# A change to a kernel

A Trainium2 kernel in raw Bass. Each change is traced through the code before it is run; then its result is given, and at the end why.

## The inputs

From the reference program:

~~~python
kernel_name = 'mk_cond_resid_d4_seqx_r4_e3e60c'
~~~

The reference program's inputs, by name, type and shape:

~~~text
x: float32 [8, 256, 1024]
itok_B_0_4: int32 [8]
condB_codebook: float32 [8]
itok_B_0_2: int32 [8]
itok_B_0_7: int32 [8]
L0_cond_weight: float32 [1024, 1024]
L0_cond_lora_A: float32 [5, 1024, 32]
L0_cond_lora_B_w: float32 [1024, 32]
L1_cond_weight: float32 [1024, 1024]
L1_cond_scale_log: float32 [1024, 8, 1]
L1_cond_lora_A: float32 [64, 1024]
L1_cond_lora_B: float32 [1024, 64]
L2_cond_W: float32 [1024, 1024]
L2_cond_lora_A: float32 [5, 1024, 32]
L2_cond_lora_B_w: float32 [1024, 32]
L3_cond_W: float32 [1024, 1024]
L3_cond_Wr: float32 [8, 1024]
L3_cond_A: float32 [8, 16, 1024]
L3_cond_B: float32 [8, 1024, 16]
~~~

## The kernel

This version passes the check below. Parts that the changes do not touch are left out, as marked.

~~~python
from contextlib import ExitStack
from math import factorial
import concourse.bass as bass
from concourse import mybir
ALU = mybir.AluOpType
ACT = mybir.ActivationFunctionType
AX = mybir.AxisListType
F32 = mybir.dt.float32
F32R = mybir.dt.float32r
I32 = mybir.dt.int32
U32 = mybir.dt.uint32
P = 128
# ... lines 13 to 18 left out
BANK = 512
class Chain:
    def __init__(self, eng, sem):
        self.eng, self.sem, self.n = eng, sem, 0
# ... lines 23 to 26 left out
def build(nc, x, lab0, codebook, lab2, lab7, W0, A0, B0, W1, scale_log, A1, B1, W2, A2, B2, W3, Wr, A3, B3, out):
    BATCH, SEQ, D = x.shape
    LABELS, _, R = A0.shape
    R1 = A1.shape[0]
    E, RE, _ = A3.shape
    ER = E * RE
    KT = D // P
    G1 = scale_log.shape[1]
    LEVELS = codebook.shape[0]
    TILES = BATCH * SEQ // P
    PER_BATCH = SEQ // P
    C_H, C_LOGIT, C_LOW2 = D, D + ER, D + ER + E
    C_ALL = C_LOW2 + LABELS * R
    NR = ER + E
    assert (D, PER_BATCH, D // G1, ER, KT, LEVELS, R1, R) == (1024, 2, P, P, 8, 8, 64, 32)
    C_A = D + R
    B2_PASS = KT - 1
# ... lines 44 to 50 stand in the diff
    STEPS = ("M1", "E1", "E2", "M2", "M4", "M6", "M5", "F11", "M7", "F21", "F22", "M3", "F12")
    LEFT = ("A12", "A11", "A21", "A22", "S3", "S2", "S1", "S4")
    LEFT_FIRST = ("A12", "A11", "A21", "A22", "S2", "S1", "S3", "S4")
    SUMS = ("S1", "S3", "S2", "S4")
    COPIES = ("M1", "M6", "M5", "M7")
    OUTS = ("C11", "C21", "C22", "C12")
    def count(b, names, name, ahead=0):
        return b * len(names) + (ahead * len(names) + names.index(name) + 1)
    def left_count(b, name, ahead=0):
        if isinstance(b, int) and b == 0 and not ahead:
            return LEFT_FIRST.index(name) + 1
        return count(b, LEFT, name, ahead)
    RIGHT = (("B11", 0), ("B11", 1), ("B11", 2), ("B11", 3), ("B21", 0), ("B21", 1), ("T4", 0), ("T4", 1), ("B21", 2),
             ("B21", 3), ("T4", 2), ("T4", 3), ("T2", 0), ("T2", 1), ("T2", 2), ("T2", 3),
             ("T1", 0), ("T1", 1), ("T1", 2), ("T1", 3), ("B22", 0), ("B22", 1), ("B22", 2), ("B22", 3))
    def right_count(op, k):
        return RIGHT.index((op, k)) + 1
    def sum_count(op, k):
        return 2 * k + ("T1", "T2").index(op) + 1
# ... lines 70 to 86 left out
    def nth(names, name, p=0):
        return names.index((name, p)) + 1
# ... lines 89 to 95 left out
    with ExitStack() as ctx:
        def sb(name, shape, dt=F32):
            return ctx.enter_context(nc.sbuf_tensor(name, shape, dt))
        def sem(name):
            return ctx.enter_context(nc.semaphore(name))
        ident = sb("ident", [P, P])
        book = sb("book", [P, LEVELS])
        steps = sb("steps", [P, LEVELS])
# ... lines 104 to 113 left out
        def place(name, at, shape, dt=F32):
# ... lines 115 to 118 left out
        T_LO = 42240
# ... lines 120 to 124 left out
        ldelta = [place("ldelta0", T_LO + 37120, [P, D]), place("ldelta1", 196608, [P, D])]
        g, g_lo = place("g", 84480, [P, KT, C_LOW2]), place("g_lo", 84480, [P, KT, C_LOW2], F32R)
        scale, rscale = place("scale", 200704, [P, KT, G1]), place("rscale", 200960, [P, KT, G1])
        exp_t, exp_n = place("exp_t", 201216, [P, 2, KT, G1]), place("exp_n", 201728, [P, KT, G1], I32)
# ... lines 129 to 132 left out
        qtmp = place("qtmp", 133888, [P, KT, P])
# ... lines 134 to 137 left out
        a_t = place("a_t", 162816, [P, KT, C_A])
# ... lines 139 to 181 left out
        HALVES = (slice(0, HD // 2), slice(HD // 2, HD))
# ... lines 183 to 190 left out
        at_row = [slice(HD + 128 * n, HD + 128 * (n + 1)) for n in range(4)]
# ... lines 192 to 203 left out
        def row(n, rows=slice(0, P), width=D):
            return a_t[rows, n, 0:width]
        a3_st, b1_st, b2_st, a1_st = row(6), row(5), row(4, width=KT * R), row(3)
        wr_st, wr_tr = place("wr_st", 37120, [P, KT, Q]), place("wr_tr", 37120 + 4 * KT * Q, [P, KT, Q])
        b1_raw = b1_st[:, 0:KT * R1].rearrange("p (k r) -> p k r", k=KT)
        b2_raw = b2_st.rearrange("p (k r) -> p k r", k=KT)
        acc = ctx.enter_context(nc.psum_tensor("acc", [P, 2, 3 * BANK], F32))
        aux = ctx.enter_context(nc.psum_tensor("aux", [P, 2 * BANK], F32))
        BANKS = {"X": acc[:, 0, 0:BANK], "E1": acc[:, 0, BANK:BANK + 2 * E_W], "Y": acc[:, 0, 2 * BANK:3 * BANK],
                 "W": acc[:, 1, 0:BANK], "Z": acc[:, 1, BANK:2 * BANK], "E2": acc[:, 1, 2 * BANK:2 * BANK + 2 * E_W]}
        E_BANK = (BANKS["E1"], BANKS["E2"])
# ... lines 215 to 244 left out
        h_used = sem("h_used")
        acc_done = sem("acc_done")
        acc_free = sem("acc_free")
        acc_part = sem("acc_part")
        w_eye, w0_eye = sem("w_eye"), sem("w0_eye")
        w_hi_done = sem("w_hi_done")
        w_split = sem("w_split")
        b2_hd, b2_done = sem("b2_hd"), sem("b2_done")
        u_hd, u_sum, u_done = sem("u_hd"), sem("u_sum"), sem("u_done")
        a1_zero, a1_hd, a1_done = sem("a1_zero"), sem("a1_hd"), sem("a1_done")
        b1_t, b1_hd, b1_done = sem("b1_t"), sem("b1_hd"), sem("b1_done")
        tables = sem("tables")
        ld_done = sem("ld_done")
        ld_ready = sem("ld_ready")
# ... lines 259 to 265 stand in the diff
        dve_chain = sem("dve_chain")
        b3_t, b3_hd, b3_done = sem("b3_t"), sem("b3_hd"), sem("b3_done")
        bp_part = sem("bp_part")
        bp_added = sem("bp_added")
        vb_hd, vb_done, vb_zero = sem("vb_hd"), sem("vb_done"), sem("vb_zero")
        zeroed, eyed = sem("zeroed"), sem("eyed")
        table_hd, table_split = sem("table_hd"), sem("table_split")
        c_step, c_hd, c_split, c_sum = sem("c_step"), sem("c_hd"), sem("c_split"), sem("c_sum")
        c_t_sum, c_right_hd, c_right_split = sem("c_t_sum"), sem("c_right_hd"), sem("c_right_split")
        c_copied, c_added = sem("c_copied"), sem("c_added")
        t_sum, t3_sum, t4_sum, last_sum = sem("t_sum"), sem("t3_sum"), sem("t4_sum"), sem("last_sum")
        r_hd, r_split = sem("r_hd"), sem("r_split")
        t3_hd, t3_split = sem("t3_hd"), sem("t3_split")
        e_hd, e_split = sem("e_hd"), sem("e_split")
# ... lines 280 to 293 left out
        E_FIRST, SEL_FIRST = 2, 2
        w1_rows = nc.dram_tensor("w1_rows", [KT, P, D], F32).ap()
        x_rows = x.rearrange("b s d -> (b s) d")
        out_rows = out.rearrange("b s d -> (b s) d")
        def slices(w):
            return w.rearrange("(k p) i -> p k i", p=P)
        def table_count(stage, k):
            return KT * stage + k + 1
        def wait_used(eng, p, k):
            if k < KT - 1:
                eng.wait_ge(h_used, (KT - 1) * p + k + 1)
            else:
                eng.wait_ge(acc_done, p + 1)
        def a_block(m, ks=slice(0, KT)):
# ... lines 308 to 313 stand in the diff
                     "A21": (HALF + p, FIRST), "S3": (HALF + p, FIRST), "D22": (HALF + p, FIRST),
                     "A22": (HALF + p, SECOND), "S1": (HALF + p, SECOND)}[name]
            return a_block(m, ks)
        def c_left(name, p):
            slot = C_LEFT.index((name, p)) % 4
            return ring_hi[:, slot], ring_lo[:, slot]
        def pair_schedule(eng, pair):
            pair(0, True, True)
            with eng.Fori(1, BATCH - 1) as b:
                pair(b, False, True)
            pair(BATCH - 1, False, False)
        a3_tiles = [(k, min(KT, k + 3)) for k in range(0, KT, 3)]
        def w3_at(k):
            return acc[:, 1, 0:D] if k % 2 else aux[:, :]
# ... lines 328 to 331 left out
        def _(sp):
# ... lines 333 to 336 left out
            def load_w1(n):
                sp.dma_start(row(n), W1[n * P:(n + 1) * P, :]).then_inc(w1_in[n], 16)
            for k in range(KT):
# ... lines 340 to 342 left out
                if k == 1:
                    sp.dma_start(w_st[:, 0, 2:KT], slices(W2)[:, 2:KT, 0:P]).then_inc(w_in[0], 16)
                    sp.wait_ge(wr_clear, 1)
                    for a in range(QUARTERS):
                        sp.dma_start(wr_st[a * Q:a * Q + E],
                                     Wr.rearrange("e (k a q) -> a e k q", a=QUARTERS, q=Q)[a]).then_inc(wr_in, 16)
                if k == 3:
                    sp.dma_start(a3_st, A3.rearrange("e r d -> (e r) d")).then_inc(a3_in, 16)
                if k == 6:
                    sp.dma_start(row(3, slice(0, R1)), A1).then_inc(a1_in, 16)
            load_w2(1)
            sp.dma_start(b1_raw, B1.rearrange("(k p) r -> p k r", p=P)).then_inc(lora_in, 16)
            sp.dma_start(book[:], codebook.rearrange("(a c) -> a c", a=1).to_broadcast([P, LEVELS])).then_inc(tables_in, 16)
            sp.dma_start(scale[:], scale_log.rearrange("(k p) g a -> p k (g a)", p=P)).then_inc(tables_in, 16)
# ... lines 357 to 378 left out
            def rows_away(n):
                sp.wait_ge(w1e_done, n + 1)
                for c in range(QUARTERS):
                    sp.dma_start(w1_rows[n].rearrange("(a r) (c f) -> c r a f", r=Q, c=QUARTERS)[c],
                                 row(n, slice(c * Q, (c + 1) * Q)).rearrange("r (a f) -> r a f", a=QUARTERS)
                                 ).then_inc(rows_out[n], 16)
            def rows_back(n):
                sp.wait_ge(rows_out[n], 16 * QUARTERS)
                if n == 0:
                    sp.wait_ge(w_split, splits(KT - 2))
                else:
                    sp.wait_ge(w1_t, 2 * n)
                sp.dma_start(wq[:], w1_rows[n]).then_inc(wq_in, 16)
            rows_away(0)
            rows_back(0)
            rows_away(1)
            rows_away(2)
            rows_away(3)
            rows_back(1)
            for k in range(KT):
# ... lines 399 to 411 stand in the diff
            rows_away(7)
            rows_back(6)
            rows_back(7)
            def load_x(row, dst=x_st, landed=x_in):
                for a in range(QUARTERS):
                    f0 = a * (D // QUARTERS)
                    sp.dma_start(dst[a * Q:(a + 1) * Q].rearrange("r (c f) -> r c f", c=QUARTERS),
                                 x_rows[bass.ds(row, P), f0:f0 + D // QUARTERS].rearrange("(c r) f -> r c f", r=Q)
                                 ).then_inc(landed, 16)
            def store(b, name, c=slice(0, HD), after=0):
                rows, c0 = b * (2 * P) + (0, P)[name[1] == "2"], (0, HD)[name[2] == "2"]
                sp.wait_ge(out_ready, count(b, OUTS, name) + after)
                sp.dma_start(out_rows[bass.ds(rows, P), c0 + c.start:c0 + c.stop],
                             parts[PART_OF[name]][:, c]).then_inc(out_done[PART_OF[name]], 16)
# ... lines 426 to 431 left out
            for l in range(LABELS):
                for a in range(QUARTERS):
                    sp.dma_start(a0_raw[a * Q:(a + 1) * Q, :, l * R:(l + 1) * R],
                                 A0[l].rearrange("(a k q) r -> a q k r", a=QUARTERS, q=Q)[a]).then_inc(a0_in, 16)
# ... lines 436 to 459 left out
        def _(pool):
            def add_eye(tile, m):
                return pool.tensor_tensor(tile[:, m, :], tile[:, m, :], ident[:], ALU.add)
# ... lines 463 to 476 left out
            def eye_delta(n):
                pool.wait_ge(v_ready, n + 1)
                at = ldelta[n % 2][:, n * P:(n + 1) * P]
                pool.tensor_tensor(at, at, ident[:], ALU.add).then_inc(ld_eye, 1)
            def eye_w0(k):
                pool.wait_ge(w0_in[k], 32)
                at = w0_raw[:, k, k * P:(k + 1) * P]
                pool.tensor_tensor(at, at, ident[:], ALU.add).then_inc(w0_eye, 1)
# ... lines 485 to 503 left out
            def select(c, label_, src, c0, ks):
                pool.tensor_copy(sel_raw[:, ks, c:c + R], src[:, ks, bass.ds(label_ * R + c0, R)]).then_inc(sel_ready, 1)
            def select_both(l0, l2, ks=slice(0, KT)):
                select(0, l0, a0_raw, 0, ks)
                select(R, l2, ce, NR, ks)
# ... lines 509 to 516 left out
            def left_sums(b):
                pool.wait_ge(l_split, count(b, LEFT, "A22"))
                pool.sem_inc(room_seen, 1)
                left_sum("S1", "A21", "A22", ALU.add)
# ... lines 521 to 529 left out
            for p in range(HALF):
                pool.wait_ge(c_split, nth(C_LEFT, "A22", p))
                c_left_sum("S1", "A21", "A22", p, ALU.add)
# ... lines 533 to 537 left out
            for p in range(HALF):
                pool.wait_ge(c_split, nth(C_LEFT, "S3", p))
                c_left_sum("D22", "S2", "S3", p, ALU.add)
# ... lines 541 to 543 left out
            pool.wait_ge(a0_in, 16 * LABELS * QUARTERS)
# ... lines 545 to 551 left out
            for n, rows in enumerate((slice(0, 2 * R), slice(2 * R, P))):
# ... lines 553 to 569 left out
        def _(act):
# ... lines 571 to 595 left out
                    act.wait_ge(wr_t, 1)
                    act.copy(hg_hi[:, :, C_LOGIT:C_LOW2], wr_tr[:, :, 0:E]).then_inc(wr_hd, 1)
                if k == 6:
                    act.wait_ge(a1_in, 16)
                    act.copy(a_hi[0:R1], a1_st[0:R1]).then_inc(a1_hd, 1)
            w2_high(1)
            act.wait_ge(a1_hd, 1)
            act.copy(a_hi[R1:2 * R1], a_hi[0:R1].bitcast(F32)).then_inc(a1_hd, 1)
            act.wait_ge(b1_t, 1)
            act.mul(bst[0:R1], aux[0:R1, :], 0.5).then_inc(b1_hd, 1)
            act.wait_ge(small_in, 64)
            act.mul(bs[:, :, 0:R], b2_raw, 0.5).then_inc(b2_hd, 1)
            def copy_delta(n):
                act.wait_ge(ld_done, n + 1)
# ... lines 610 to 620 stand in the diff
                for gr in range(G1):
                    at = a_t[:, n, gr * P:(gr + 1) * P]
                    act.activation(at, at, ACT.Copy, scale=rscale[:, n, gr:gr + 1]).then_inc(n_ready, 1)
            def evacuate(dst, slot, row0, rows, width):
                parts = thirds(width)
                part = parts[0][1]
                banks = acc[row0:row0 + rows, slot, :].rearrange("p (n c) -> p n c", n=3)
                even = 3 if width == 3 * part else 2
                last = act.copy(dst[:, 0:even * part].rearrange("p (n c) -> p n c", n=even), banks[:, 0:even, 0:part])
                if even == 2:
                    last.then_inc(acc_part, 1)
                    last = act.copy(dst[:, 2 * part:width], banks[:, 2, 0:width - 2 * part])
                last.then_inc(acc_free, 1)
            def w2_step(t):
                act.wait_ge(acc_done, pass_of(t - 2) + 1)
                w2_high(t)
            def w1_high(n):
                act.wait_ge(w1_t, 2 * (n + 1))
                act.wait_ge(acc_done, pass_of(KT + n - 2) + 1)
                w_high(n, wt[:])
            def out_g(m):
                p = pass_of(m)
                act.wait_ge(acc_done, p + 1)
                evacuate(g[:, m, :], p % 2, 0, P, C_LOW2)
            def out_a(n):
                p = pass_of(KT + n)
                act.wait_ge(acc_done, p + 1)
                evacuate(a_t[:, n, :], p % 2, 0, P, C_A)
            def w0_high(k):
                act.wait_ge(w0_eye, k + 1)
                wait_used(act, KT, k)
                act.copy(hg_hi[:, k, 0:C_A], w0_raw[:, k, 0:C_A]).then_inc(split_hi, 1)
            out_g(0)
# ... lines 654 to 730 stand in the diff
            out_a(5)
            out_a(6)
            def c_left_high(name, p):
                at = C_LEFT.index((name, p))
                if at >= 4:
                    before, q_ = C_LEFT[at - 4]
                    act.wait_ge(c_step, nth(C_STEPS, C_LAST_USE[before], q_))
                if name[0] != "A":
                    act.wait_ge(c_sum, nth(C_SUMS, name, p))
                act.copy(quartered(c_left(name, p)[0]), c_raw(name, p)).then_inc(c_hd, 1)
            def next_left_high(at):
                c_left_high(*C_LEFT[at])
            def table_high(kind, k):
                end = 2048 * (k + 1) if kind == "m" else 16384 + 4 * C_W * (k + 1)
# ... lines 745 to 749 left out
            def c_copy(dst, n, name, p, after, cols=slice(0, HD)):
# ... lines 751 to 774 left out
            for p in range(HALF):
                c_copy(c12[:, p], C_X[p], "M1", p, "M1")
                next_left_high(4 * p + 4)
                if p == 0:
                    act.wait_ge(table_split, len(C_TABLES))
                    act.mul(ub[:, :, 0:R], a_t[:, :, D:C_A], 0.5).then_inc(u_hd, 1)
                    act.mul(ub[:, FIRST, 2 * R:3 * R], a_t[:, FIRST, D:C_A], -0.5).then_inc(u_hd, 1)
                    act.wait_ge(u_sum, 1)
                    act.mul(ub[:, SECOND, 2 * R:3 * R], a_t[:, SECOND, D:C_A], 0.5).then_inc(u_hd, 1)
# ... lines 784 to 793 left out
                c_copy(ce[:, p, :], C_E1[p], "E1", p, "E1b", slice(0, C_W))
                next_left_high(4 * p + 6)
                next_left_high(4 * p + 7)
                c_copy(ce[:, HALF + p, :], C_E2[p], "E2", p, "E2b", slice(0, C_W))
# ... lines 798 to 802 left out
            def left_high(b, name, ahead=0):
                if name[0] == "A":
                    act.wait_ge(x_tr, b * 4 + (ahead * 4 + ("A11", "A12", "A21", "A22").index(name) + 1))
# ... lines 806 to 831 left out
            def others_high(ks):
                act.copy(e_all[:, ks, EH:E_W], ce[:, ks, 0:NR]).then_inc(e_hd, 1)
            def sel_high(ks=slice(0, KT)):
                act.copy(e_all[:, ks, 0:EH], sel_raw[:, ks, :]).then_inc(e_hd, 1)
            def vb_high(half):
                rows = slice(half * 2 * R, (half + 1) * 2 * R)
# ... lines 838 to 858 left out
            others_high(slice(0, KT))
# ... lines 860 to 993 left out
        def _(dve):
# ... lines 995 to 999 left out
            def w2_low(t):
                w_low(t, w_st[:, t % 2], t + 1)
# ... lines 1002 to 1005 left out
            for k in range(KT):
# ... lines 1007 to 1013 left out
                if k == 1:
                    w_low(0, w_st[:, 0, 2:KT], 1, w_lo[:, 0, 2:KT], w_hi[:, 0, 2:KT])
                    dve.wait_ge(wr_in, 16 * QUARTERS)
# ... lines 1017 to 1031 left out
            w2_low(1)
            dve.wait_ge(b1_hd, 1)
            dve.scalar_tensor_tensor(out=bst[R1:2 * R1], in0=aux[0:R1, :], scalar=0.5,
                                     in1=bst[0:R1].bitcast(F32), op0=ALU.mult, op1=ALU.subtract).then_inc(b1_done, 1)
            dve.wait_ge(tables_in, 32)
            link(dve.tensor_scalar(tmp8[:, 0:LEVELS], book[:], -1.0, None, ALU.mult))
            link(dve.tensor_tensor(tmp8[:, 0:LEVELS], tmp8[:, 0:LEVELS], book[:], ALU.max))
# ... lines 1039 to 1041 left out
            link(dve.tensor_scalar(book[:], book[:], tmp8[:, 10:11], None, ALU.mult))
            link(dve.tensor_tensor(thr[:, 0:7], book[:, 0:7], book[:, 1:8], ALU.add))
            link(dve.tensor_scalar(thr[:, 0:7], thr[:, 0:7], 0.5, None, ALU.mult))
            link(dve.tensor_tensor(steps[:, 0:7], book[:, 1:8], book[:, 0:7], ALU.subtract))
            def th(j):
                return thr[:, j:j + 1]
            link(dve.tensor_tensor(th(1), th(1), th(3), ALU.min))
            link(dve.tensor_tensor(th(5), th(5), th(3), ALU.max))
            link(dve.tensor_tensor(th(0), th(0), th(1), ALU.min))
            link(dve.tensor_tensor(th(6), th(6), th(5), ALU.max))
            link(dve.tensor_scalar(th(2), th(2), th(1), th(3), ALU.max, ALU.min))
            link(dve.tensor_scalar(th(4), th(4), th(3), th(5), ALU.max, ALU.min))
            xs, n_f, r_, p_ = scale[:], rscale[:], exp_t[:, 0], exp_t[:, 1]
            link(dve.tensor_scalar(xs, xs, EXP_LOW, EXP_HIGH, ALU.max, ALU.min))
            link(dve.tensor_scalar(n_f, xs, LOG2E, ROUND, ALU.mult, ALU.add))
            link(dve.tensor_scalar(n_f, n_f, ROUND, None, ALU.subtract))
            link(dve.scalar_tensor_tensor(out=r_, in0=n_f, scalar=-LN2_HIGH, in1=xs, op0=ALU.mult, op1=ALU.add))
            link(dve.scalar_tensor_tensor(out=r_, in0=n_f, scalar=-LN2_LOW, in1=r_, op0=ALU.mult, op1=ALU.add))
            link(dve.tensor_scalar(p_, r_, 1.0 / factorial(EXP_TERMS), None, ALU.mult))
            for d in range(EXP_TERMS - 1, 0, -1):
                link(dve.scalar_tensor_tensor(out=p_, in0=p_, scalar=1.0 / factorial(d), in1=r_,
                                              op0=ALU.add, op1=ALU.mult))
            link(dve.tensor_scalar(p_, p_, 1.0, None, ALU.add))
            link(dve.tensor_scalar(n_f, n_f, 127.0, float(1 << 23), ALU.add, ALU.mult))
            link(dve.tensor_copy(exp_n[:], n_f))
            link(dve.tensor_tensor(xs, p_, exp_n[:].bitcast(F32), ALU.mult))
            dve.reciprocal(rscale[:], xs).then_inc(tables, 1)
            def labels():
                dve.wait_ge(small_in, 64)
                nb = 2 * BATCH
                link(dve.tensor_copy(labf[:, 0:nb], labi[:]))
                link(dve.tensor_scalar(labf[:, nb:], labf[:, 0:nb], 0.0, float(LABELS), ALU.is_lt, ALU.mult))
                link(dve.tensor_tensor(labf[:, 0:nb], labf[:, 0:nb], labf[:, nb:], ALU.add))
                link(dve.tensor_scalar(labf[:, 0:nb], labf[:, 0:nb], 0.0, LABELS - 1.0, ALU.max, ALU.min))
                dve.tensor_copy(labu[:], labf[:, 0:nb]).then_inc(tables, 1)
                dve.wait_ge(made, 3)
                link(dve.tensor_copy(iota_f[:], iota_i[:]))
                link(dve.tensor_copy(lab7f[:], lab7i[:]))
                for b in range(BATCH):
                    last = dve.tensor_scalar(bias7[:, b, :], iota_f[:], lab7f[:, b:b + 1], 5.0, ALU.is_equal, ALU.mult)
                link(last)
            def split_b2():
# ... lines 1084 to 1124 stand in the diff
                for half in range(2):
                    ks = slice(half * HALF, (half + 1) * HALF)
                    dve.transpose(wt[:].rearrange("p k (c r) -> p c k r", r=Q)[:, :, ks].bitcast(U32),
                                  wq[:].rearrange("p (c k q) -> p c k q", c=QUARTERS, q=Q)[:, :, ks].bitcast(U32)
                                  ).then_inc(w1_t, 1)
            def add_delta(x):
                dve.wait_ge(w1_in[x], 16)
                dve.wait_ge(ld_ready, x + 1)
                dve.tensor_tensor(row(x), row(x), ldelta[x % 2][:], ALU.add).then_inc(v_ready, 1)
            def add_bp(rows, slot, psum_rows, width):
                for bank, (c0, c1) in enumerate(thirds(width)):
                    last = dve.tensor_tensor(bp[rows, c0:c1], acc[psum_rows, slot, bank * BANK:bank * BANK + c1 - c0],
                                             bp[rows, c0:c1], ALU.add)
                    if bank < 2:
                        last.then_inc(bp_part, 1)
                last.then_inc(bp_added, 1)
            def w1_low(n):
                w_low(n, wt[:], KT + n + 1)
            def w0_low(k):
                dve.wait_ge(split_hi, KT + k + 1)
                dve.tensor_tensor(hg_lo[:, k, 0:C_A], w0_raw[:, k, 0:C_A], hg_hi[:, k, 0:C_A].bitcast(F32),
                                  ALU.subtract).then_inc(h_ready, 1)
# ... lines 1147 to 1227 stand in the diff
            w1_low(7)
            def add_or_take(dst, a, b, op, sem_):
                dve.tensor_tensor(dst, a, b, op).then_inc(sem_, 1)
            def c_left_low(at):
                name, p = C_LEFT[at]
                hi, lo = c_left(name, p)
                dve.wait_ge(c_hd, at + 1)
                dve.tensor_tensor(quartered(lo), c_raw(name, p), quartered(hi).bitcast(F32), ALU.subtract).then_inc(c_split, 1)
            def table_low(kind, k):
                dve.wait_ge(table_hd, C_TABLES.index((kind, k)) + 1)
                dst, src_, high = {"m": (m_lo[:, k], c_block(("B11", "B21")[k // HALF], k % HALF), m_hi[:, k]),
                                   "g": (x_lo[:, k, 0:NR], g[:, k, D:C_LOW2], x_hi[:, k, 0:NR]),
                                   "a": (x_lo[:, k, NR:], a2_raw[:, k, :], x_hi[:, k, NR:])}[kind]
                dve.tensor_tensor(dst, src_, high.bitcast(F32), ALU.subtract).then_inc(table_split, 1)
# ... lines 1242 to 1252 left out
            def low_rank_low(ks, c, scalar, n):
                dve.wait_ge(u_hd, n)
                dve.scalar_tensor_tensor(out=ub[:, ks, c + R:c + 2 * R], in0=a_t[:, ks, D:C_A], scalar=scalar,
                                         in1=ub[:, ks, c:c + R].bitcast(F32), op0=ALU.mult,
                                         op1=ALU.subtract).then_inc(u_done, 1)
            def c_add(name, p, dst, n, step, other):
                dve.wait_ge(c_step, nth(C_STEPS, step, p))
                dve.wait_ge(c_copied, nth(C_COPIED, other, p))
                src_ = {"M1": c12, "U2": c12, "U3": c21}[other][:, p]
                add_or_take(dst[:, p], c_bank(n), src_, ALU.add, c_added)
            def add_low_rank(name):
                dve.wait_ge(c_copied, nth(C_COPIED, name))
                c0, c1 = C_V_COLS[name]
                add_or_take(bp[0:R, c0:c1], c_bank(C_V[name])[0:R, 0:c1 - c0], bp[0:R, c0:c1], ALU.add, c_added)
# ... lines 1267 to 1291 left out
            def others_low(ks, n):
                dve.wait_ge(e_hd, n)
                dve.tensor_tensor(e_all[:, ks, E_W + EH:], ce[:, ks, 0:NR], e_all[:, ks, EH:E_W].bitcast(F32),
                                  ALU.subtract).then_inc(e_split, 1)
            def sel_low(n, ks=slice(0, KT)):
                dve.wait_ge(e_hd, n)
                dve.tensor_tensor(e_all[:, ks, E_W:E_W + EH], sel_raw[:, ks, :], e_all[:, ks, 0:EH].bitcast(F32),
                                  ALU.subtract).then_inc(e_split, 1)
            def turn_block(h, src_):
                for half in range(2):
                    ks = slice(half * HALF, (half + 1) * HALF)
                    dve.transpose(xr[h].rearrange("p k (c r) -> p c k r", r=Q)[:, :, ks].bitcast(U32),
                                  src_[:].rearrange("p (c k q) -> p c k q", c=QUARTERS, q=Q)[:, :, ks].bitcast(U32)
                                  ).then_inc(x_tr, 1)
            def x_turn(b, h, ahead=0):
                dve.wait_ge(x_in, b * (32 * QUARTERS) + 16 * QUARTERS * (2 * ahead + h))
# ... lines 1308 to 1319 left out
            low_rank_low(slice(0, KT), 0, 0.5, 1)
            dve.wait_ge(u_done, 1)
            add_or_take(a_t[:, SECOND, D:C_A], a_t[:, SECOND, D:C_A], a_t[:, FIRST, D:C_A], ALU.add, u_sum)
# ... lines 1323 to 1354 left out
            for n in range(8):
# ... lines 1356 to 1358 left out
                if n == 5:
                    dve.wait_ge(x_first_in, 16 * QUARTERS)
# ... lines 1361 to 1368 left out
            for lead in (R, 3 * R):
                rows = slice(lead, lead + R)
# ... lines 1371 to 1373 left out
            for half in range(2):
                dve.wait_ge(b3_hd, half + 1)
                cols = slice(half * HD, (half + 1) * HD)
                dve.tensor_tensor(b3_lo[:, cols], aux[:, cols], b3_hi[half][:].bitcast(F32),
                                  ALU.subtract).then_inc(b3_done, 1)
            for n, (name, p) in enumerate(by_turns("M5", "M3")):
# ... lines 1380 to 1386 left out
                if n == 5:
                    others_low(slice(0, KT), 1)
# ... lines 1389 to 1417 left out
            def pair(b, first, ahead):
                def done(name):
                    dve.wait_ge(step_done, count(b, STEPS, name))
                def v_copy(h):
                    dve.wait_ge(second_copied, b * 2 + (h + 1))
                    sums = (w.unsqueeze(1).to_broadcast([P, 2, 2 * R]) for w in (E_BANK[h][:, 0:EH], hl[h][:, 0:EH]))
                    dve.tensor_tensor(v_sb[:], *sums, ALU.add).then_inc(v_out, 1)
# ... lines 1425 to 1441 left out
                def best_two(h):
# ... lines 1443 to 1447 left out
                    link(dve.tensor_tensor(hl[h][:, EH:], E_BANK[h][:, EH:E_W], hl[h][:, EH:], ALU.add))
                    link(dve.tensor_tensor(lg, hl[h][:, EH + ER:], bias7[:, b, :], ALU.add))
# ... lines 1450 to 1454 left out
                def gated(h):
                    dve.wait_ge(e_ready, b * 2 + (h + 1))
                    link(dve.tensor_scalar(gate[:, 26:27], gate[:, 24:25], 1.0, 0.5, ALU.add, ALU.mult))
                    link(dve.reciprocal(gate[:, 27:28], gate[:, 26:27]))
                    link(dve.tensor_scalar(gate[:, 28:29], gate[:, 27:28], gate[:, 24:25], None, ALU.mult))
                    link(dve.tensor_scalar(g0, iota_f[:], idx[:, 0:1], gate[:, 27:28], ALU.is_equal, ALU.mult))
                    link(dve.tensor_scalar(g1, iota_f[:], idx[:, 1:2], gate[:, 28:29], ALU.is_equal, ALU.mult))
                    link(dve.tensor_tensor(g0, g0, g1, ALU.add))
                    if h == 1:
                        dve.wait_ge(g_tr, b * 2 + 1)
                    dve.tensor_tensor(hg[:], hl[h][:, EH:EH + ER].rearrange("p (e r) -> p e r", e=E),
                                      g0.unsqueeze(2).to_broadcast([P, E, RE]), ALU.mult).then_inc(hg_ready, 1)
                def out(name, bank, step, copied, c=slice(0, HD)):
                    done(step)
                    dve.wait_ge(part_copied, count(b, COPIES, copied))
                    part = parts[PART_OF[name]][:, c]
                    dve.tensor_tensor(part, BANKS[bank][:, c], part, ALU.add).then_inc(out_ready, 1)
# ... lines 1472 to 1475 left out
                if first:
# ... lines 1477 to 1505 left out
                    dve.wait_ge(l_split, LEFT.index("S4") + 1)
# ... lines 1507 to 1553 left out
                add_or_take(c12, c12, parts[PART_OF["M5"]][:], ALU.add, last_sum)
# ... lines 1555 to 1561 left out
        def _(pe):
# ... lines 1563 to 1565 left out
            def tile_of(stage, k, at, slot, pairs, banks=(0, 1, 2), low=None):
                pe.wait_ge(h_ready, table_count(stage, k))
                for n, (a, b) in enumerate(pairs):
                    if n == 2 and low is not None:
                        pe.wait_ge(w_split, low)
                    for bank in banks:
                        c0, c1 = thirds(WIDTHS[stage])[bank]
                        last = pe.matmul(acc[0:a.shape[-1], slot, bank * BANK:bank * BANK + c1 - c0],
                                         a[:, k, :], b[:, k, c0:c1], start=(at == 0 and n == 0),
                                         stop=(at == KT - 1 and n == len(pairs) - 1), skip_group_check=True)
                if 2 in banks:
                    last.then_inc(h_used if at < KT - 1 else acc_done, 1)
# ... lines 1578 to 1582 left out
            def turn_w3(k):
# ... lines 1584 to 1586 left out
                for n in [n for n in range(KT) if n != k] + [k]:
                    if n == k:
                        pe.wait_ge(w3_eye, k + 1)
                    last = turn_tile(w3_at(k)[:, n * P:(n + 1) * P], g[:, n, k * P:(k + 1) * P])
                last.then_inc(w3_t, 1)
# ... lines 1592 to 1609 left out
            def turn_a3(tiles):
                for bank in tiles:
                    k0, k1 = a3_tiles[bank]
                    for k in range(k0, k1):
                        last = turn_tile(a3_at(bank, k0, k1)[:, k - k0, 0:ER], a3_st[:, k * P:(k + 1) * P])
                last.then_inc(a3_t, 1)
# ... lines 1616 to 1638 left out
            def turn_b1():
                pe.wait_ge(lora_in, 16)
                pe.wait_ge(h_ready, KT)
                for n in range(KT):
                    last = pe.transpose(aux[0:R1, n * P:(n + 1) * P], b1_raw[:, n], ident[:])
                last.then_inc(b1_t, 1)
            def delta(n):
                if n == 0:
                    pe.wait_ge(b1_done, 1)
                    pe.wait_ge(a1_zero, 1)
                    pe.wait_ge(a1_done, 1)
                    pe.wait_ge(a1_hd, 2)
                else:
                    pe.wait_ge(ld_ready, n)
                for a, first in ((a_hi, True), (a_lo, False)):
                    for bank in range(2):
                        cols = slice(bank * BANK, (bank + 1) * BANK)
                        last = pe.matmul(aux[:, cols], bst[:, n * P:(n + 1) * P], a[:, cols], start=first, stop=not first,
# ... lines 1657 to 1663 stand in the diff
                    pe.wait_ge(w_hi_done, t + 1)
                else:
                    pe.wait_ge(w_split, splits(t))
                pe.wait_ge(acc_free, p + 1)
                for k in range(KT):
                    if (p, k) == B1_AT:
                        turn_b1()
                    if (p, k) in DELTA_AT:
                        delta(DELTA_AT[p, k])
                    tile_of(stage, k, k, p % 2, three_pairs(stage, t % 2), low=splits(t) if (p, k) == (1, 0) else None)
            for p in range(1, 2 * KT + 1):
                if p in DELTA_FIRST:
                    delta(DELTA_FIRST[p])
                if p == B2_PASS:
# ... lines 1678 to 1680 left out
                    continue
# ... lines 1682 to 1684 left out
            def three(dst, a, b, start=False, stop=False):
                (ah, al), (bh, bl) = a, b
                for n, (p, q) in enumerate(((ah, bh), (ah, bl), (al, bh))):
                    last = pe.matmul(dst, p, q, start=start and n == 0, stop=stop and n == 2, skip_group_check=True)
                return last
# ... lines 1690 to 1693 left out
            def c_product(n, name, p, op, step, start=False):
                pe.wait_ge(c_split, nth(C_LEFT, name, p))
                hi, lo = c_left(name, p)
                for k in range(HALF):
                    if op in ("B11", "B21"):
                        if p == 0:
                            pe.wait_ge(table_split, C_TABLES.index(("m", k if op == "B11" else HALF + k)) + 1)
                    elif p == 0:
                        pe.wait_ge(c_right_split, nth(C_RIGHT, op, k))
                    last = three(c_bank(n), (hi[:, k, :], lo[:, k, :]), (c_right_hi(op, k), c_right_lo(op, k)),
                                 start=start and k == 0)
                last.then_inc(c_step, 1)
            def c_others(n, name, p, half):
                pe.wait_ge(c_split, nth(C_LEFT, name, p))
                hi, lo = c_left(name, p)
                for k in range(HALF):
                    at = half * HALF + k
                    if p == 0:
                        pe.wait_ge(table_split, C_TABLES.index(("a", at)) + 1)
                    last = three(c_bank(n)[:, 0:C_W], (hi[:, k, :], lo[:, k, :]), (x_hi[:, at], x_lo[:, at]),
                                 start=at == 0)
                last.then_inc(c_step, 1)
            def low_rank(n, step, c, parts_of):
                for at, (k, hi, lo) in enumerate(parts_of):
# ... lines 1718 to 1720 left out
                    last = pe.matmul(c_bank(n)[0:R, 0:width], ub[:, k, c:c + R], lo, start=False, stop=at == KT - 1,
                                     skip_group_check=True)
                last.then_inc(c_step, 1)
# ... lines 1724 to 1763 left out
            for k in range(KT):
                last = turn_tile(aux[:, k * P:(k + 1) * P], b3_raw[:, k].rearrange("p e r -> p (e r)"))
            last.then_inc(b3_t, 1)
# ... lines 1767 to 1781 left out
            def pair(b, first, ahead):
                def product(bank, name, op, ks, start=False, c=slice(0, HD)):
                    slot = SLOT[name]
                    for k in ks:
# ... lines 1786 to 1789 left out
                        last = three(BANKS[bank][:, c], (left_hi[:, slot, k, :], left_lo[:, slot, k, :]),
                                     (right_hi(op, k)[:, c], right_lo(op, k)[:, c]), start=start and k == 0)
                    return last
                def others(h, ks):
                    for k in ks:
# ... lines 1795 to 1799 left out
                        last = pe.matmul(E_BANK[h][:, 0:E_W], left_lo[:, slot, k % HALF, :], e_all[:, k, 0:E_W],
                                         start=False, stop=False, skip_group_check=True)
                    return last
                def finish(bank, h, half, c=slice(0, HD)):
                    cols, at = slice(half * HD + c.start, half * HD + c.stop), BANKS[bank][:, c]
# ... lines 1805 to 1836 left out
                def wait_out(name):
                    if not first:
                        pe.wait_ge(out_ready, b * len(OUTS) + (OUTS.index(name) + 1 - len(OUTS)))
# ... lines 1840 to 1928 left out
~~~

## The check

Each version is built for the chip and then run in the instruction-level simulator with its race detector on. The run must end, and the outputs must be finite and agree with the reference within bounds. A version can fail by a data race, a semaphore race, a deadlock, NaN or inf, wrong values, a read of memory that it has not written, or a refusal by the build. The simulator fills memory that was never written with NaN and refuses most reads of bytes that still belong to an earlier tile. The race detector takes semaphore waits and drains, with what follows from them, as order. Queue order serves between TensorE's matmuls and transposes, except in the row-tile case below; on another engine it does not order a compute instruction's write after an earlier compute instruction's read, whatever the distance. It also counts as data races, when nothing orders them, two engines on one PSUM bank and 32-partition quadrant, reads included; two matmuls from different row tiles of one tiling mode into one bank and quadrant; and two Pool instructions in which different Q7 cores both read or both write the same 16 partitions, the cores being counted from each operand's start partition. A wait on an engine's compute instruction covers its earlier compute instructions. Most reads of SBUF or PSUM bytes last written under another tensor's name are refused, padding included.

## Change 1, to the kernel above

~~~diff
--- before.py
+++ after.py
@@ -44,7 +44,6 @@
     HALF = KT // 2
     HD = D // 2
     Q = 32
-    NEST = (6, 5, 4, 3)
     QUARTERS = P // Q
     EH, E_W = 2 * R, 2 * R + NR
     C_W = NR + LABELS * R
@@ -259,7 +258,7 @@
         ld_eye = sem("ld_eye")
         v_ready = sem("v_ready")
         n_ready = sem("n_ready")
-        dq_step, dq_added = sem("dq_step"), sem("dq_added")
+        dq_ready, scaled = sem("dq_ready"), sem("scaled")
         w1e_done = sem("w1e_done")
         rows_out, wq_in = [sem(f"rows_out{n}") for n in range(KT)], sem("wq_in")
         w1_t = sem("w1_t")
@@ -308,6 +307,8 @@
             return a_t[:, ks, 0:D].rearrange("p k (a f) -> p k a f", a=QUARTERS)[:, :, :, bass.ds(m * Q, Q)]
         def quartered(w):
             return w.rearrange("p k (a q) -> p k a q", a=QUARTERS)
+        def sums(n):
+            return (q, qtmp)[n % 2]
         FIRST, SECOND = slice(0, HALF), slice(HALF, KT)
         def c_raw(name, p):
             m, ks = {"A11": (p, FIRST), "S2": (p, FIRST), "A12": (p, SECOND), "S4": (p, SECOND),
@@ -399,13 +400,13 @@
                 wait_used(sp, KT, k)
                 sp.dma_start(w0_raw[:, k, 0:D], W0[k * P:(k + 1) * P, :]).then_inc(w0_in[k], 16)
                 sp.dma_start(w0_raw[:, k, D:C_A], B0[k * P:(k + 1) * P, :]).then_inc(w0_in[k], 16)
+            rows_back(2)
             rows_away(4)
-            rows_back(2)
+            rows_back(3)
             rows_away(5)
-            rows_back(3)
             rows_back(4)
+            rows_back(5)
             rows_away(6)
-            rows_back(5)
             sp.wait_ge(ld_done, KT)
             for l in range(LABELS):
                 sp.dma_start(a2_raw[:, :, l * R:(l + 1) * R], A2[l].rearrange("(k p) r -> p k r", p=P)).then_inc(a2_in, 16)
@@ -610,11 +611,12 @@
                 if n >= 2:
                     act.wait_ge(w1e_done, n - 1)
                 act.copy(ldelta[n % 2][:], aux[:, :]).then_inc(ld_ready, 1)
-            def raise_(n, j):
-                for h in range(2):
-                    ks = slice(h * HALF, (h + 1) * HALF)
-                    act.wait_ge(dq_step, 2 * (n * len(NEST) + NEST.index(j)) + h + 1)
-                    act.add(q[:, ks], q[:, ks], steps[:, j - 1:j]).then_inc(dq_added, 1)
+            def scale_up(n):
+                act.wait_ge(dq_ready, n + 1)
+                at = row(n).rearrange("p (a k q) -> p k a q", a=QUARTERS, q=Q)
+                for k in range(KT):
+                    act.activation(at[:, k], sums(n)[:, k].rearrange("p (a q) -> p a q", a=QUARTERS), ACT.Copy,
+                                   scale=scale[:, n, k:k + 1]).then_inc(scaled, 1)
             def normalise(n):
                 act.wait_ge(v_ready, n + 1)
                 act.wait_ge(tables, 1)
@@ -654,77 +656,56 @@
             w2_step(2)
             copy_delta(0)
             normalise(0)
-            raise_(0, 6)
             copy_delta(1)
-            raise_(0, 5)
             w2_step(3)
-            raise_(0, 4)
             out_g(1)
-            raise_(0, 3)
             normalise(1)
+            scale_up(0)
             w2_step(4)
-            raise_(1, 6)
             out_g(2)
-            raise_(1, 5)
-            raise_(1, 4)
-            raise_(1, 3)
             copy_delta(2)
             normalise(2)
             w2_step(5)
             out_g(3)
-            for j in NEST:
-                raise_(2, j)
+            scale_up(1)
             copy_delta(3)
-            normalise(3)
             w2_step(6)
             out_g(4)
-            for j in NEST:
-                raise_(3, j)
+            normalise(3)
+            scale_up(2)
             copy_delta(4)
-            normalise(4)
             w2_step(7)
             out_g(5)
-            for j in NEST:
-                raise_(4, j)
+            normalise(4)
+            scale_up(3)
+            out_g(6)
+            copy_delta(5)
             w1_high(0)
-            copy_delta(5)
-            out_g(6)
             normalise(5)
             act.wait_ge(acc_done, B2_PASS + 1)
             evacuate(bp[R:2 * R, :], B2_PASS % 2, 0, R, C_LOW2)
-            for k in range(3):
+            for k in range(6):
                 w0_high(k)
-            raise_(5, 6)
-            w0_high(3)
-            w0_high(4)
-            raise_(5, 5)
-            w0_high(5)
-            raise_(5, 4)
+            w1_high(1)
             w0_high(6)
             w0_high(7)
+            out_g(7)
+            scale_up(4)
             copy_delta(6)
-            w1_high(1)
-            out_g(7)
-            raise_(5, 3)
-            normalise(6)
-            raise_(6, 6)
-            raise_(6, 5)
-            copy_delta(7)
-            raise_(6, 4)
             w1_high(2)
             out_a(0)
-            raise_(6, 3)
-            normalise(7)
-            raise_(7, 6)
-            raise_(7, 5)
+            normalise(6)
+            scale_up(5)
+            copy_delta(7)
             w1_high(3)
             out_a(1)
-            raise_(7, 4)
-            raise_(7, 3)
+            normalise(7)
             w1_high(4)
             out_a(2)
+            scale_up(6)
             w1_high(5)
             out_a(3)
+            scale_up(7)
             w1_high(6)
             out_a(4)
             w1_high(7)
@@ -1084,41 +1065,28 @@
                 dve.wait_ge(b2_hd, 1)
                 dve.scalar_tensor_tensor(out=bs[:, :, R:], in0=b2_raw, scalar=0.5, in1=bs[:, :, 0:R].bitcast(F32),
                                          op0=ALU.mult, op1=ALU.subtract).then_inc(b2_done, 1)
-            def nest(x, *js):
+            def quantise(x, *js):
+                n = a_t[:, x, 0:D].rearrange("p (k i) -> p k i", k=KT)
                 for j in js:
-                    for h in range(2):
-                        ks = slice(h * HALF, (h + 1) * HALF)
-                        n = a_t[:, x, 0:D].rearrange("p (k i) -> p k i", k=KT)[:, ks]
-                        if j == NEST[0]:
-                            dve.wait_ge(n_ready, G1 * x + HALF * (h + 1))
-                            if x:
-                                dve.wait_ge(w1e_done, x)
-                            dve.tensor_scalar(q[:, ks], n, th(j), steps[:, j:j + 1], ALU.is_gt, ALU.mult).then_inc(dq_step, 1)
-                            continue
-                        dve.wait_ge(dq_added, 2 * (x * len(NEST) + NEST.index(j + 1)) + h + 1)
-                        step = dve.scalar_tensor_tensor(out=q[:, ks], in0=n, scalar=th(j), in1=q[:, ks],
-                                                        op0=ALU.is_gt, op1=ALU.mult)
-                        if j in NEST:
-                            step.then_inc(dq_step, 1)
-                        else:
-                            link(step)
-            def plain(x, j):
-                n = a_t[:, x, 0:D].rearrange("p (k i) -> p k i", k=KT)
-                link(dve.tensor_scalar(qtmp[:], n, th(j), steps[:, j:j + 1], ALU.is_gt, ALU.mult))
-                if j:
-                    link(dve.tensor_tensor(q[:], q[:], qtmp[:], ALU.add))
-                else:
-                    link(dve.scalar_tensor_tensor(out=q[:], in0=qtmp[:], scalar=book[:, 0:1], in1=q[:],
-                                                  op0=ALU.add, op1=ALU.add))
+                    if j == 0:
+                        dve.wait_ge(n_ready, G1 * (x + 1))
+                        link(dve.tensor_scalar(sums(x)[:], n, th(0), steps[:, 0:1], ALU.is_gt, ALU.mult))
+                        continue
+                    if j == 1 and x:
+                        dve.wait_ge(scaled, KT * x)
+                    link(dve.tensor_scalar(sums(x + 1)[:], n, th(j), steps[:, j:j + 1], ALU.is_gt, ALU.mult))
+                    if j < 6:
+                        link(dve.tensor_tensor(sums(x)[:], sums(x)[:], sums(x + 1)[:], ALU.add))
+                    else:
+                        dve.scalar_tensor_tensor(out=sums(x)[:], in0=sums(x + 1)[:], scalar=book[:, 0:1], in1=sums(x)[:],
+                                                 op0=ALU.add, op1=ALU.add).then_inc(dq_ready, 1)
+                        dve.wait_ge(dq_ready, x + 1)
             def finish_w1(x):
+                dve.wait_ge(scaled, KT * (x + 1))
                 dve.wait_ge(ld_eye, x + 1)
-                at = row(x).rearrange("p (a k q) -> p k a q", a=QUARTERS, q=Q)
-                for k in range(KT):
-                    last = dve.scalar_tensor_tensor(
-                        out=at[:, k], in0=q[:, k].rearrange("p (a q) -> p a q", a=QUARTERS), scalar=scale[:, x, k:k + 1],
-                        in1=ldelta[x % 2][:, k * P:(k + 1) * P].rearrange("p (a q) -> p a q", a=QUARTERS),
-                        op0=ALU.mult, op1=ALU.add)
-                last.then_inc(w1e_done, 1)
+                at = row(x).rearrange("p (a k q) -> p a k q", a=QUARTERS, q=Q)
+                change = ldelta[x % 2][:].rearrange("p (k a q) -> p a k q", a=QUARTERS, q=Q)
+                dve.tensor_tensor(at, at, change, ALU.add).then_inc(w1e_done, 1)
             def turn_w1(n):
                 dve.wait_ge(w_split, splits(KT + n - 1))
                 dve.wait_ge(wq_in, 16 * (n + 1))
@@ -1147,81 +1115,74 @@
             w2_low(2)
             split_b2()
             add_delta(0)
-            nest(0, 6, 5)
+            quantise(0, 0, 1, 2, 3)
             add_delta(1)
-            nest(0, 4, 3, 2)
-            plain(0, 1)
             w2_low(3)
-            plain(0, 0)
+            quantise(0, 4, 5, 6)
+            quantise(1, 0)
+            w2_low(4)
             finish_w1(0)
-            nest(1, 6, 5)
-            w2_low(4)
-            nest(1, 4, 3, 2)
+            quantise(1, 1, 2, 3)
             add_delta(2)
-            plain(1, 1)
+            quantise(1, 4, 5, 6)
+            quantise(2, 0)
             w2_low(5)
-            plain(1, 0)
             finish_w1(1)
-            nest(2, 6, 5, 4, 3, 2)
+            quantise(2, 1, 2, 3)
             add_delta(3)
             w2_low(6)
-            plain(2, 1)
-            plain(2, 0)
+            quantise(2, 4, 5, 6)
+            quantise(3, 0)
             finish_w1(2)
-            nest(3, 6, 5, 4, 3, 2)
+            quantise(3, 1, 2, 3)
             add_delta(4)
             w2_low(7)
-            plain(3, 1)
-            plain(3, 0)
+            quantise(3, 4, 5, 6)
+            quantise(4, 0)
+            turn_w1(0)
             finish_w1(3)
-            nest(4, 6, 5, 4)
-            turn_w1(0)
-            nest(4, 3, 2)
+            quantise(4, 1, 2, 3)
             add_delta(5)
             w1_low(0)
-            plain(4, 1)
-            turn_w1(1)
             dve.wait_ge(acc_free, 2 + B2_PASS + 1)
             dve.wait_ge(acc_part, B2_PASS + 1)
             add_bp(slice(R, 2 * R), B2_PASS % 2, slice(R, 2 * R), C_LOW2)
-            plain(4, 0)
+            turn_w1(1)
             w0_low(0)
-            finish_w1(4)
             w0_low(1)
+            quantise(4, 4)
             w0_low(2)
-            nest(5, 6)
             w0_low(3)
+            quantise(4, 5)
             w0_low(4)
-            nest(5, 5)
             w0_low(5)
-            nest(5, 4)
+            w1_low(1)
             w0_low(6)
             w0_low(7)
+            quantise(4, 6)
+            quantise(5, 0)
+            turn_w1(2)
+            finish_w1(4)
+            quantise(5, 1, 2, 3)
             add_delta(6)
-            nest(5, 3, 2)
-            w1_low(1)
-            plain(5, 1)
-            plain(5, 0)
+            w1_low(2)
+            quantise(5, 4, 5, 6)
+            quantise(6, 0)
+            turn_w1(3)
             finish_w1(5)
-            turn_w1(2)
-            nest(6, 6, 5, 4)
+            quantise(6, 1, 2, 3)
             add_delta(7)
-            w1_low(2)
-            nest(6, 3, 2)
-            turn_w1(3)
-            plain(6, 1)
-            plain(6, 0)
+            w1_low(3)
+            quantise(6, 4, 5, 6)
+            quantise(7, 0)
+            turn_w1(4)
             finish_w1(6)
-            nest(7, 6, 5, 4)
-            w1_low(3)
-            nest(7, 3, 2)
-            turn_w1(4)
-            plain(7, 1)
-            plain(7, 0)
-            finish_w1(7)
+            quantise(7, 1, 2, 3)
             w1_low(4)
             turn_w1(5)
+            quantise(7, 4, 5, 6)
             w1_low(5)
+            finish_w1(7)
             turn_w1(6)
             w1_low(6)
             turn_w1(7)
@@ -1657,7 +1618,7 @@
                                          skip_group_check=True)
                 last.then_inc(ld_done, 1)
             DELTA_FIRST = {3: 2, 7: 5}
-            DELTA_AT = {(1, 3): 0, (1, 6): 1, (4, 2): 3, (5, 6): 4, (8, 2): 6, (9, 5): 7}
+            DELTA_AT = {(1, 3): 0, (1, 6): 1, (4, 0): 3, (5, 3): 4, (9, 6): 6, (11, 0): 7}
             B1_AT = (1, 0)
             def one_pass(stage, p, t):
                 if p == 1:
~~~

### Trace

1. The hunks in order.
 - `NEST` goes.
 - `dq_step, dq_added` become `dq_ready, scaled`.
 - `sums(n)` picks `q` or `qtmp` by parity.
 - SP: `rows_back(2)`, `rows_back(3)` and `rows_back(5)` move ahead of `rows_away(4)`, `(5)` and `(6)`.
 - ACT: `raise_` becomes `scale_up`, which reads `sums(n)` and `scale` and writes `row(n)`; the ACT order changes.
 - DVE: `nest`/`plain` become `quantise`; `finish_w1` becomes one `tensor_tensor`; the DVE order changes.
 - PE: `DELTA_AT` moves deltas 3, 4, 6 and 7.

2. Names. `v_copy` has `sums = (...)`; is the new function shadowed? That assignment is local to `v_copy`, and `scale_up` and `quantise` see the outer function. The printed uses of `NEST`, `dq_step` and `dq_added` are all removed. The semaphore count is unchanged and nothing is allocated.

3. Operands of `scale_up`: the output `at[:, k]` is [128, 4, 32] with step 256, the input is contiguous, and the scale is a [128, 1] fp32 operand. `normalise` already uses that form; the Trainium skill allows ScalarE a per-partition pointer scale. `finish_w1` uses a `tensor_tensor` over p a k q, with steps 256, 32, 1 for `at` and 32, 128, 1 for `change`. `c_left_low` already gives `tensor_tensor` three unmergeable free dims through `a_block`, so the rank is legal. Input and output are the same pattern, so the in-place add is safe.

4. Values. The sum is book[0] plus steps_j for every j with n > th_j, j = 0..6: seven terms, each once. j=0 initialises `sums(x)`, 1..5 add, 6 adds `book[:, 0:1]`. The sum is scaled by `scale[:, n, k]` into layout (a k q), then `ldelta` viewed as (k a q) is added; element (k, a, q) meets its partner. This is the old formula up to rounding.

5. Buffers. Does the scratch of x+1 overwrite data that ACT still reads? x=0: sum in `q`, scratch `qtmp`. `quantise(1, 0)` writes `qtmp`; its last DVE reader is covered by `dve.wait_ge(dq_ready, 1)`. `quantise(1, 1)` writes `q`, which `scale_up(0)` reads, after `scaled >= 8`. Middle, x=4: sum in `q`, scratch `qtmp`, which `scale_up(3)` read, after `scaled >= 32`. Last, x=7: scratch `q` waits `scaled >= 56`, closing `scale_up(6)`. For `quantise(2, 0)` into `q`, `scale_up(0)` was already awaited in trip 1. Closed by `if j == 1 and x`.

6. Does `scale_up(n)` overwrite normalised values too soon? It waits `dq_ready >= n+1`, posted by the last j=6 op; the earlier DVE readers are linked. `scale` is ready because `normalise` waited `tables`. `finish_w1` waits `scaled >= 8(x+1)` and `ld_eye`, so all eight writes and Pool's add have landed. Its `w1e_done` then gates `rows_away` and `copy_delta(n)` at n-1. `out_a(n)` later overwrites row n, but its pass depends on `wq`, whose load waited `rows_out[n]`.

7. Deadlock, the early part. ACT `scale_up(0)` needs `dq_ready` 1; DVE reaches it after `w2_low(3)`, whose high part ACT issued earlier. `quantise(1, 0)` needs `normalise(1)`, ahead of `scale_up(0)` on ACT. `finish_w1(0)` needs `scaled` 8, free by then. `copy_delta(2)` waits `w1e_done` 1, which DVE posts before `add_delta(2)`. PE delta 3 at (4, 0) needs `ld_ready` 3, and pass 4 needs `w2_low(4)` and `out_g(2)`, all earlier. Delta 4 at (5, 3) needs `ld_ready` 4: `copy_delta(3)` precedes `w2_step(6)` and needs `ld_done` 4, from delta 3, and `w1e_done` 2.

8. Middle. `scale_up(2)` needs `quantise(2, 6)`, which follows `w2_low(6)`; `w2_step(6)` is earlier on ACT. `normalise(3)` precedes `scale_up(2)` and `quantise(3, 0)` precedes `finish_w1(2)`, consistent. `scale_up(3)` needs `dq_ready` 4, after `w2_low(7)`. `turn_w1(0)` needs `wq_in` 16, from `w1e_done` 1 and `w2_low(6)`. `w1_high(0)` needs `w1_t` 2 and pass 6. `acc_free` reaches 2+7+1 = 10 with `out_g(0..6)` and the bp evacuation, matching DVE's wait. `turn_w1(1)` needs `rows_back(1)`, after `rows_away(3)`: `w1e_done` 4, posted.

9. W0. The SP loads wait pass 8, which needs `w2_low(7)` and `acc_free` 9 (`out_g(6)`), and now holds no delta. `w1_high(1)` sits between `w0_high(5)` and `(6)`: `w1_t` 4 precedes `w0_low(0)` on DVE, and `acc_done` 9 is pass 8. DVE has `w1_low(1)` after `w0_low(5)`, the same order. `quantise(4, 6)` follows; `scale_up(4)` follows `out_g(7)`. No cycle.

10. Late SP moves. `rows_back(2)` needs `w1_t` 4, met without `rows_away(4)`. `turn_w1(2)` on DVE now precedes `finish_w1(4)`, so `rows_away(4)` in front would have blocked; the move agrees. `rows_back(3)` needs `w1_t` 6 and `rows_away(4)` (`w1e_done` 5), both before `turn_w1(3)`. `rows_back(4)` needs `rows_away(5)`, `w1e_done` 6, before `turn_w1(4)`. `rows_back(5)` needs `w1_t` 10 and precedes `rows_away(6)`; `turn_w1(5)` follows. `rows_back(6)` comes after `rows_away(7)`, `w1e_done` 8, and `finish_w1(7)` precedes `turn_w1(6)`.

11. Late deltas. Delta 6 at (9, 6): pass 9 needs `acc_free` 10, `w1_low(0)` and the W0 tables; `copy_delta(6)` waits `w1e_done` 5, which DVE posts before `add_delta(6)`. `w1_high(2)` waits pass 9, after that copy. Delta 7 at (11, 0): pass 11 needs `w1_low(2)` and `acc_free` 12 (`out_a(0)`), both before ACT's `copy_delta(7)`; then `w1_high(3)` needs pass 10 and `w1_t` 8. `w1_high(4)` waits pass 11 and `w1_t` 10, and `turn_w1(4)` precedes `finish_w1(6)`, which needs `scale_up(6)` behind it. `finish_w1(7)` needs `scale_up(7)`, behind `out_a(3)` (pass 12, needing `w1_low(3)`). All ordered.

12. Hidden lines. Pool's order of `eye_delta` against `eye_w0` is left out. DVE still adds delta 5 before `w0_low(0)` and delta 6 after `w0_low(7)`, as earlier, and needs `ld_eye` no sooner relative to `w0_low`. SP's A2 loads still follow `ld_done` 8, so the later delta 7 keeps its operands. Where `q` overlaps other tiles is not printed.

13. Forecast: no fault found. The riskiest access is the scratch write into the buffer that ACT is scaling from, closed by `dve.wait_ge(scaled, KT * x)`. The residual risk lies in the hidden placement of `q` and in Pool's order. A pass is expected.

Verdict before the run: it passes the check (chance of passing: 86 in 100).

### Result

The version passed the check.

## Why change 1 passed

A near version deadlocked:

~~~text
DeadlockException: Deadlock detected!
simulate(): machine quiescent with 20 timeline(s) still parked — deadlock:
  core 0 I-152: parked on SemWait { wait: SyncWait { sync_type: semaphore, id: 184, ant_name: Some("w1e_done"), wait_mode: sem_ge_imm, wait_value: Some(5), wait_reg: None }, receive_overhead_ns: 0 }
  core 0 I-1810: parked on SemWait { wait: SyncWait { sync_type: semaphore, id: 193, ant_name: Some("wq_in"), wait_mode: sem_ge_imm, wait_value: Some(48), wait_reg: None }, receive_overhead_ns: 7 }
[cut]
~~~

From that version to this one:

~~~diff
--- before.py
+++ after.py
@@ -401,11 +401,11 @@
                 sp.dma_start(w0_raw[:, k, 0:D], W0[k * P:(k + 1) * P, :]).then_inc(w0_in[k], 16)
                 sp.dma_start(w0_raw[:, k, D:C_A], B0[k * P:(k + 1) * P, :]).then_inc(w0_in[k], 16)
+            rows_back(2)
             rows_away(4)
-            rows_back(2)
+            rows_back(3)
             rows_away(5)
-            rows_back(3)
             rows_back(4)
+            rows_back(5)
             rows_away(6)
-            rows_back(5)
             sp.wait_ge(ld_done, KT)
             for l in range(LABELS):
~~~

The easiest place to break is the cycle between SP and DVE through `w1e_done` and `wq_in`. The changed DVE order runs `turn_w1(2)` before `finish_w1(4)`. `turn_w1(2)` waits `wq_in` for 16 * 3 = 48, which only `rows_back(2)` brings. `finish_w1(4)` makes `w1e_done` 5, which `rows_away(4)` waits for.

In the near version SP issues `rows_away(4)` ahead of `rows_back(2)`. Its message fits: one wait is parked on `w1e_done` 5, likely `rows_away(4)`, the other on `wq_in` 48, likely `turn_w1(2)`. The rule comes from the code: each queue stands at its wait, and each wait needs an instruction behind the other.

Here `rows_back(2)` comes first. It needs only row 2 already stored and `w1_t` 4 from `turn_w1(1)`, so DVE passes on to `finish_w1(4)`.

`rows_back(3)` before `rows_away(5)` matters likewise: `turn_w1(3)` precedes `finish_w1(5)`. `rows_back(5)` before `rows_away(6)` is not required by the printed DVE order, since `finish_w1(6)` precedes `turn_w1(5)`.

The kernel before the change could keep the older SP order because its DVE ran `finish_w1(4)` and `finish_w1(5)` before `turn_w1(2)`. The scratch reuse is held by `dve.wait_ge(scaled, KT * x)`. A chip was not run.

The trace in hindsight. Step 10 decided it: it paired `turn_w1(2)` with `finish_w1(4)` and said that `rows_away(4)` in front would have blocked, which is the cycle in the near version's message. Recounted, its waits hold: `w1e_done` 5, 6 and 8, `w1_t` 4, 6 and 10. Step 5's `scaled` values 8, 32 and 56 are also right.

Step 12 rested on left-out lines: Pool's order of `eye_delta` against `eye_w0`, and where `q` lies. The pass settles both for the simulator, for this input; it settles nothing about a chip.

To carry over. When a change reorders one engine's stages, walk the partner queue's waits in its own order, and check for each pair that the load one side waits for is not queued behind a wait for something that side does later.
